# A change to a kernel

A Trainium2 kernel in Tile for eight cores. Each change is traced through the code before it is run; then its result is given, and at the end why.

## The inputs

From the reference program:

~~~python
kernel_name = 'mk_adaln_d1_jaxref_r8_930825'
~~~

The reference program's inputs, by name, type and shape, before any split over the cores:

~~~text
L0_attn_hidden_states: bfloat16 [1, 1024, 512]
L0_attn_wq: bfloat16 [512, 512]
L0_attn_bq: bfloat16 [512]
L0_attn_wk: bfloat16 [512, 512]
L0_attn_bk: bfloat16 [512]
L0_attn_wv: bfloat16 [512, 512]
L0_attn_bv: bfloat16 [512]
L0_attn_wl: bfloat16 [512, 512]
L0_attn_bl: bfloat16 [512]
L0_ffn_gate: bfloat16 [8, 16]
L0_ffn_kernel: bfloat16 [512, 512]
L0_ffn_bias: bfloat16 [512]
L0_ffn_lora_A: bfloat16 [16, 32, 512]
L0_ffn_lora_B: bfloat16 [16, 512, 32]
L0_ffn_lora_A_shared: bfloat16 [32, 512]
L0_ffn_lora_B_shared: bfloat16 [512, 32]
L0_c: bfloat16 [1, 512]
L0_wmod: bfloat16 [512, 3072]
~~~

## The kernel

This version passes the check below.

~~~python
from contextlib import ExitStack
from concourse import bass, mybir, libnrt
from concourse.libnrt import CoreAddress, get_dma_mask_from_physical, logical_to_physical_core_id
BF = mybir.dt.bfloat16
F32 = mybir.dt.float32
ALU = mybir.AluOpType
ACTF = mybir.ActivationFunctionType
AX = mybir.AxisListType
GROUPS = [list(range(8))]
MESH = ("core_a", "core_b", "hbm")
def input_shard_spec():
    return {
        "L0_attn_hidden_states": (None, MESH, None),
        "L0_ffn_gate": (MESH, None),
        "L0_wmod": (None, MESH),
    }
def kernel(tc, ins, outs):
    ins = {k: v[tuple(slice(None) for _ in v.shape)] for k, v in ins.items()}
    with ExitStack() as stack:
        sb = stack.enter_context(tc.sbuf_pool(name="sb", bufs=1))
        banks = {b: stack.enter_context(tc.psum_pool(name="bank" + b, bufs=1)) for b in "ABCDEFGH"}
        stack.enter_context(tc.manual_schedule())
        body(tc, ins, outs[0], sb, banks)
def body(tc, ins, out, sb, banks):
    nc = tc.nc
    V, S, G, PE, SP = nc.vector, nc.scalar, nc.gpsimd, nc.tensor, nc.sync
    qd = [slice(r * 32, (r + 1) * 32) for r in range(4)]
    def t(shape, dt, name):
        return sb.tile(shape, dt, name=name)
    def psum(bank, shape, dt, name):
        return banks[bank].tile(shape, dt, name=name, tag=bank)
    one = nc.const_aps.tensor(1.0, [128, 512], BF)
    S.preload_act_table_set("natural_log_exp_and_others")
    x = t([128, 512], BF, "x")
    c4 = t([128, 4], BF, "c4")
    wm = t([128, 4, 384], BF, "wm")
    w = {n: [t([128, 2, 512], BF, f"w{n}{h}") for h in range(2)] for n in "kqv"}
    kern = t([128, 4, 512], BF, "kern")
    la = t([128, 4, 512], BF, "la")
    lb = t([128, 64, 32], BF, "lb")
    lbs = t([128, 4, 32], BF, "lbs")
    gbc = t([128, 16], BF, "gbc")
    acat = t([128, 512], BF, "acat")
    bcat = t([128, 512], BF, "bcat")
    brow = t([128, 512], BF, "brow")
    def load_w(n, h):
        src = ins["L0_attn_w" + n].rearrange("(c p) i -> p c i", p=128)
        return SP.dma_start(out=w[n][h][:], in_=src[:, 2 * h:2 * h + 2])
    SP.dma_start(out=c4[:], in_=ins["L0_c"][0].rearrange("(p k) -> p k", p=128))
    SP.dma_start(out=wm[:], in_=ins["L0_wmod"].rearrange("(p k) c -> p k c", p=128))
    SP.dma_start(out=gbc[:], in_=ins["L0_ffn_gate"].to_broadcast([128, 16]))
    SP.dma_start(out=x[:], in_=ins["L0_attn_hidden_states"][0])
    load_w("k", 0)
    load_w("k", 1)
    load_w("q", 0)
    V.memset(brow[:], 0.0)
    for i, n in enumerate("kqv"):
        SP.dma_start(out=brow[i:i + 1, :], in_=ins["L0_attn_b" + n][None, :])
    wps = psum("F", [128, 256], F32, "wps")
    def fill(n):
        for _ in range(n):
            PE.matmul(wps[:], one[:, 0:128], one[:, 0:256], start=True, stop=True)
    fill(15)
    ident = t([128, 128], BF, "ident")
    G.memset(ident[:], 0.0)
    G.affine_select(out=ident[:], in_=ident[:], compare_op=ALU.not_equal, fill=1.0, base=0,
                    pattern=[[-1, 128]], channel_multiplier=1)
    qp = t([128, 32, 32], BF, "qp")
    kp = t([128, 32, 32], BF, "kp")
    eps = t([128, 1], F32, "eps")
    nmean = t([128, 128], BF, "nmean")
    s4 = t([128, 4, 32], BF, "s4")
    i32 = t([128, 32], F32, "i32")
    i8 = t([128, 8], F32, "i8")
    m4 = t([128, 4], F32, "m4")
    m16 = t([128, 16], F32, "m16")
    vbd0 = t([128, 2304], BF, "vbd")
    vbd = vbd0[:].rearrange("p (s r t) -> p s r t", s=32, r=4)
    kbd0 = t([128, 4096], BF, "kbd")
    kbd = kbd0[:].rearrange("p (s r t) -> p s r t", s=32, r=4)
    V.memset(eps[:], 1e-5)
    V.memset(s4[:], 0.0)
    V.memset(kp[:, :, 16:32], 0.0)
    V.tensor_reduce(i32[:], ident[:].rearrange("p (r q) -> p q r", q=32), AX.X, ALU.add)
    V.tensor_reduce(m4[:], ident[:].rearrange("p (r q) -> p r q", q=32), AX.X, ALU.add)
    V.tensor_reduce(m16[:], ident[:].rearrange("p (n g) -> p n g", g=8), AX.X, ALU.add)
    V.tensor_reduce(i8[:], ident[:].rearrange("p (n g) -> p g n", g=8), AX.X, ALU.add)
    V.memset(bcat[64:128], 0.0)
    V.memset(acat[64:128], 0.0)
    e4 = t([128, 4], F32, "e4")
    S.activation(e4[:], c4[:], ACTF.Exp, scale=-1.0)
    V.tensor_scalar(e4[:], e4[:], 1.0, None, ALU.add)
    V.reciprocal(e4[:], e4[:])
    V.tensor_tensor(e4[:], e4[:], c4[:], ALU.mult)
    V.tensor_copy(s4[:, :, 0], e4[:])
    V.tensor_tensor(s4[:, :, 1], e4[:], s4[:, :, 0], ALU.subtract)
    S.activation(vbd0[:, 0:2048].rearrange("p (a b) -> p a b", b=512), one.unsqueeze(1).to_broadcast([128, 4, 512]), ACTF.Copy, scale=0.0)
    S.activation(vbd0[:, 2048:2304], one[:, 0:256], ACTF.Copy, scale=0.0)
    V.memset(qp[:, :, 16:32], 0.0)
    pn = t([128, 4], F32, "pn")
    pg = t([128, 1], F32, "pg")
    tmp = t([128, 4, 4], F32, "tmp")
    tmp2 = t([128, 16], F32, "tmp2")
    V.tensor_tensor(tmp[:], gbc[:].rearrange("p (k n) -> p k n", n=4), m4[:].unsqueeze(1).to_broadcast([128, 4, 4]), ALU.mult)
    V.tensor_tensor(tmp2[:], gbc[:], m16[:], ALU.mult)
    V.tensor_reduce(pn[:], tmp[:], AX.X, ALU.add)
    V.tensor_reduce(pg[:], tmp2[:], AX.X, ALU.add)
    mrow_p = psum("A", [96, 128], F32, "mrow_p")
    for k in range(4):
        for c in range(3):
            PE.matmul(mrow_p[c * 32:(c + 1) * 32], s4[:, k], wm[:, k, c * 128:(c + 1) * 128], start=k == 0, stop=k == 3,
                      skip_group_check=True)
    mrow = t([96, 128], BF, "mrow")
    mrow_i = S.activation(mrow[:], mrow_p[:], ACTF.Identity, bias=i32[0:96, 2:3])
    fill(3)
    mall = t([96, 8, 128], BF, "mall")
    def stats(src, name, mid=None):
        st = t([128, 6], F32, "st" + name)
        mv = t([128, 2], F32, "mv" + name)
        rstd = t([128, 1], F32, "rstd" + name)
        V.bn_stats(st[:], src)
        V.bn_aggr(mv[:], st[:])
        S.activation(rstd[:], mv[:, 1:2], ACTF.Ln, bias=eps[:])
        S.activation(rstd[:], rstd[:], ACTF.Exp, scale=-0.5)
        return mv, rstd
    with tc.collective(replica_groups=GROUPS, shared_outs=[mall[:]], sems=1) as cc:
        (rs,) = cc.sems
        inc = cc.remote_dma_broadcast_einops(mall[:], mrow[:], remote_sem=rs, repeat="R p c -> S p R c")
        mv1, rstd1 = stats(x[:], "1")
        cc.wait_inc(rs, inc, acquire=[mall[:]])
    G.memset(kbd0[:].bitcast(F32), 0.0)
    for r in range(4):
        G.memset(vbd[qd[r], :, r, 16], 1.0)
    sync = mybir.DependencyInfo(mybir.DependencyClass.Sync, mybir.DependencyReason.DATA)
    dma = load_w("q", 1)
    tc.add_manual_dep(dma.ins, mrow_i.ins.name, sync, reason="let the exchange go first")
    load_w("v", 0)
    load_w("v", 1)
    SP.dma_start(out=la[:], in_=ins["L0_ffn_lora_A"].rearrange("n r i -> (n r) i").rearrange("(k p) i -> p k i", p=128))
    SP.dma_start(out=acat[32:64, :], in_=ins["L0_ffn_lora_A_shared"])
    SP.dma_start(out=kern[:], in_=ins["L0_ffn_kernel"].rearrange("(k p) o -> p k o", p=128))
    SP.dma_start(out=lbs[:], in_=ins["L0_ffn_lora_B_shared"].rearrange("(p j) r -> p j r", j=4))
    SP.dma_start(out=bcat[64:65, :], in_=ins["L0_ffn_bias"][None, :])
    SP.dma_start(out=lb[:], in_=ins["L0_ffn_lora_B"].rearrange("n (g o) r -> (n g) o r", g=8))
    gsel = t([128, 4, 32], BF, "gsel")
    gsel2 = t([128, 8], BF, "gsel2")
    xh = t([128, 512], BF, "xh")
    sel = t([96, 3, 3], BF, "sel")
    d32 = ident[0:96, 0:96].rearrange("p (c q) -> p c q", q=32)
    V.tensor_tensor(sel[:, 2], d32[:, :, 0], d32[:, :, 1], ALU.add)
    for i in range(2):
        V.tensor_tensor(sel[:, i], sel[:, 2], d32[:, :, 2], ALU.add)
    V.tensor_copy(sel[:, 0, 0:1], sel[:, 2, 0:1])
    V.tensor_copy(sel[:, 1, 2:3], sel[:, 2, 2:3])
    gcol = t([128, 128], BF, "gcol")
    V.memset(gcol[:], 0.0)
    V.tensor_scalar(xh[:], x[:], mv1[:, 0:1], rstd1[:], ALU.subtract, ALU.mult)
    wT = {n: t([128, 4, 512], BF, "wT" + n) for n in "kqv"}
    def transpose_w(n, half, bank, kcs=(0, 1, 2, 3)):
        tp = psum(bank, [128, len(kcs), 2, 128], BF, "tp")
        for i, kc in enumerate(kcs):
            for o in range(2):
                PE.transpose(tp[:, i, o], w[n][half][:, o, kc * 128:(kc + 1) * 128], ident[:])
        dst = wT[n][:].rearrange("p k (h f) -> p k h f", h=2)[:, kcs[0]:kcs[-1] + 1, half]
        return lambda copy: copy(dst, tp[:].rearrange("p k o f -> p k (o f)"))
    transpose_w("k", 0, "B")(S.copy)
    fill(2)
    transpose_w("k", 1, "C", (0, 1))(V.tensor_copy)
    transpose_w("k", 1, "D", (2, 3))(S.copy)
    xt_p = [psum("E", [128, 3, 128], BF, "xt_p"), psum("G", [128, 1, 128], BF, "xt_p")]
    for k in range(4):
        PE.transpose(xt_p[k // 3][:, k % 3], xh[:, k * 128:(k + 1) * 128], ident[:])
    cols_p = psum("A", [128, 24], F32, "cols_p")
    cols = t([128, 24], F32, "cols")
    def columns(rs):
        for r in rs:
            PE.matmul(cols_p[:, 3 * r:3 * r + 3], mall[:, r], sel[:, {1: 0, 2: 1}.get(r % 4, 2)], start=True, stop=True)
    columns((0, 1, 2))
    V.tensor_copy(cols[:, 0:9], cols_p[:, 0:9])
    class Half:
        def __init__(self, n, h, bank):
            self.n, self.cs = n, slice(h * 256, (h + 1) * 256)
            self.p = psum(bank, [128, 256], F32, f"p{n}{h}")
            PE.matmul(self.p[:], ident[:, "kqv".index(n):"kqv".index(n) + 1].to_broadcast([128, 128]), brow[:, self.cs],
                      start=True, stop=False)
        def run(self, lhs, kcs=(0, 1, 3, 2)):
            for kc in kcs:
                PE.matmul(self.p[:], lhs[:, kc], wT[self.n][:, kc, self.cs], start=False, stop=kc == kcs[-1])
    hT = t([128, 4, 128], BF, "hT")
    hTp = t([128, 4, 128], BF, "hTp")
    for k in (0, 1, 2):
        V.tensor_scalar(hT[:, k], xt_p[0][:, k], cols[:, 4 + k:5 + k], cols[:, k:k + 1], ALU.mult, ALU.add)
    for k in (3,):
        S.activation(hT[:, k], xt_p[1][:, 0], ACTF.Identity, scale=cols[:, 4 + k:5 + k], bias=cols[:, k:k + 1])
    for k in range(3):
        G.tensor_scalar(gsel[:, k], i32[:], pn[:, k:k + 1], None, ALU.mult)
    for k in (0, 1, 2, 3):
        G.tensor_copy(hTp[:, k].rearrange("p (c a r) -> p c a r", c=4, a=8),
                      hT[:, k].rearrange("p (r a c) -> p c a r", r=4, a=8))
    evq0 = transpose_w("q", 0, "B")
    kh = [Half("k", 0, "C"), Half("k", 1, "D")]
    columns((3, 4, 5, 6, 7))
    evq0(S.copy)
    sg = t([128, 2, 4], F32, "sg")
    ag = t([128, 2, 4], F32, "ag")
    colb = t([128, 4, 2], BF, "colb")
    graw = cols[:].rearrange("p (j k) -> p j k", k=4)[:, 2:6:3]
    V.tensor_copy(cols[:, 9:24], cols_p[:, 9:24])
    V.tensor_scalar(sg[:], graw, 0.0, 0.5, ALU.is_ge, ALU.subtract)
    V.scalar_tensor_tensor(ag[:], graw, -1.0, graw, ALU.mult, ALU.max)
    V.tensor_copy(colb[:].rearrange("p k j -> p j k"), cols[:, 12:20].rearrange("p (j k) -> p j k", k=4))
    V.scalar_tensor_tensor(gcol[:, 0:8].rearrange("p (j k) -> p j k", k=4), ag[:], 0.25, sg[:], ALU.max, ALU.mult)
    def heads(tile, h):
        return tile[:, h * 16:(h + 1) * 16, 0:16]
    def evac_heads(dst, half, h):
        S.copy(heads(dst, h), half.p[:].rearrange("p (h d) -> p h d", d=16))
    def block_transpose(dst, src, h):
        V.transpose(dst[:, :, h * 16:(h + 1) * 16].rearrange("p s h -> p h s"), src[:, h * 16:(h + 1) * 16])
    kT = t([128, 32, 32], BF, "kT")
    qT = t([128, 32, 32], BF, "qT")
    grow = t([128, 128], BF, "grow")
    def block_diagonal(eng, r, ts=slice(0, 32)):
        eng.tensor_copy(kbd[qd[r], :, r, ts], kT[qd[r], :, ts])
    qh = [Half("q", 0, "H"), None]
    kh[0].run(hT)
    evac_heads(kp, kh[0], 0)
    evq1a = transpose_w("q", 1, "E", (0, 1))
    evq1b = transpose_w("q", 1, "G", (2, 3))
    pv = t([128, 2], BF, "pv")
    evq1a(V.tensor_copy)
    evq1b(S.copy)
    block_transpose(kT, kp, 0)
    block_diagonal(V, 0, slice(0, 16))
    kh[1].run(hT)
    evac_heads(kp, kh[1], 1)
    block_transpose(kT, kp, 1)
    block_diagonal(V, 0, slice(16, 32))
    qh[1] = Half("q", 1, "B")
    qh[0].run(hT)
    evac_heads(qp, qh[0], 0)
    block_transpose(qT, qp, 0)
    G.tensor_scalar(gsel[:, 3], i32[:], pn[:, 3:4], None, ALU.mult)
    for h in range(2):
        for r in (2, 3):
            block_diagonal(G, r, slice(h * 16, (h + 1) * 16))
    G.tensor_scalar(gsel2[:], i8[:], pg[:], None, ALU.mult)
    grow_p = psum("A", [128, 128], BF, "grow_p")
    PE.transpose(grow_p[:], gcol[:], ident[:])
    qh[1].run(hT)
    S.activation(grow[:], grow_p[:], ACTF.Copy, scale=2.0)
    evac_heads(qp, qh[1], 1)
    block_diagonal(V, 1)
    block_transpose(qT, qp, 1)
    V.memset(pv[64:128], 0.0)
    V.memset(pv[64:65, 0:1], 1.0)
    V.memset(nmean[:], -1.0 / (512 * 128))
    evv0 = transpose_w("v", 0, "C")
    def gate_rows(j, bank):
        gp = psum(bank, [128, 512], F32, "gp")
        for k in range(4):
            jk = j * 4 + k
            PE.matmul(gp[:, k * 128:(k + 1) * 128], ident[:, jk:jk + 1].to_broadcast([128, 128]), grow[:], start=True, stop=True)
        gt = t([128, 512], BF, f"gate{j}")
        return gt, lambda: S.copy(gt[:], gp[:])
    gb, evgb = gate_rows(1, "A")
    evv1 = transpose_w("v", 1, "D")
    evv0(S.copy)
    evgb()
    evv1(S.copy)
    kg = t([128, 4, 512], BF, "kg")
    for k in range(4):
        G.tensor_tensor(kg[:, k], kern[:, k], gb[:], ALU.mult)
    vs = t([128, 16, 32], BF, "vs")
    vh = [Half("v", 0, "G"), Half("v", 1, "C")]
    vh[0].run(hTp)
    S.copy(vs[:, :, 0:16], vh[0].p[:].rearrange("p (t d) -> p d t", d=16))
    scs = []
    for b in range(2):
        sc = psum("HB"[b], [128, 4, 4, 32], F32, "sc")
        for a in range(4):
            for c in range(4):
                s32 = (b * 4 + a) * 4 + c
                PE.matmul(sc[c * 32:(c + 1) * 32, a], qT[:, s32], kbd[:, s32], start=a == 0, stop=False,
                          skip_group_check=True)
        scs.append(sc)
    nms = []
    for b in range(2):
        nm = t([128, 16], BF, f"nm{b}")
        V.tensor_reduce(nm[:], scs[b][:].rearrange("p a r t -> p (a r) t"), AX.X, ALU.max, negate=True)
        nms.append(nm)
    Ps = []
    def softmax_exp(b):
        PE.matmul(scs[b][:].rearrange("p a r t -> p (a r) t"), ident[:], nms[b][:].unsqueeze(2).to_broadcast([128, 16, 32]),
                  start=False, stop=True, skip_group_check=True)
        P = t([128, 16, 32], BF, f"P{b}")
        S.activation(P[:], scs[b][:].rearrange("p a r t -> p (a r) t"), ACTF.Exp, scale=0.25)
        Ps.append(P)
    vh[1].run(hTp)
    softmax_exp(0)
    V.tensor_copy(vs[:, :, 16:32], vh[1].p[:].rearrange("p (t d) -> p d t", d=16))
    ga, evga = gate_rows(0, "A")
    softmax_exp(1)
    evga()
    vT = t([128, 32, 16], BF, "vT")
    PT = t([128, 32, 32], BF, "PT")
    V.transpose(vT[:].rearrange("p s d -> p d s"), vs[:])
    V.transpose(PT[:, 0:16], Ps[0][:])
    for r in (3, 2):
        S.copy(vbd[qd[r], :, r, 0:16], vT[qd[r]])
    for r in (0, 1):
        V.tensor_copy(vbd[qd[r], :, r, 0:16], vT[qd[r]])
    V.transpose(PT[:, 16:32], Ps[1][:])
    a_p = psum("E", [32, 512], F32, "a_p")
    for k in range(4):
        PE.matmul(a_p[:], gsel[:, k], la[:, k], start=k == 0, stop=k == 3)
    bs_p = psum("D", [32, 4, 128], BF, "bs_p")
    for j in range(4):
        PE.transpose(bs_p[:, j], lbs[:, j], ident[:])
    S.copy(acat[0:32, :], a_p[:])
    S.copy(bcat[32:64, :].rearrange("r (p j) -> r j p", j=4), bs_p[:])
    bT_p = psum("A", [128, 16, 8], F32, "bT_p")
    for g in range(16):
        PE.matmul(bT_p[:, g], lb[:, 4 * g:4 * g + 4], gsel2[:], start=True, stop=True)
    bv = bcat[0:32, :].rearrange("r (og g c) -> r c g og", og=8, c=4)
    for c in range(4):
        S.copy(bv[:, c], bT_p[qd[c]])
    V.tensor_tensor(bcat[:], bcat[:], gb[:], ALU.mult)
    aT_p = psum("E", [128, 4, 128], BF, "aT_p")
    for k in range(4):
        PE.transpose(aT_p[:, k], acat[:, k * 128:(k + 1) * 128], ident[:])
    aT = t([128, 4, 128], BF, "aT")
    S.copy(aT[:], aT_p[:])
    z_p = psum("G", [128, 512], F32, "z_p")
    u_p = psum("C", [128, 512], F32, "u_p")
    def zu(k):
        PE.matmul(z_p[:], colb[:, k, 0:1].to_broadcast([128, 128]), kg[:, k], start=k == 0, stop=False)
        PE.matmul(u_p[:], colb[:, k, 1:2].to_broadcast([128, 128]), kg[:, k], start=k == 0, stop=False)
    zu(0)
    zu(1)
    p_p = psum("A", [128, 2], F32, "p_p")
    cps = []
    for b in range(2):
        cp = psum("HB"[b], [128, 16, 17], F32, "cp")
        for a in range(4):
            for r in range(4):
                i = (b * 4 + a) * 4 + r
                PE.matmul(cp[r * 32:(r + 1) * 32, a * 4:(a + 1) * 4], PT[:, i], vbd[:, i, :, 0:17], start=True, stop=True,
                          skip_group_check=True)
        cps.append(cp)
    for k in range(4):
        PE.matmul(p_p[:], aT[:, k], colb[:, k], start=k == 0, stop=k == 3)
    S.copy(pv[0:64], p_p[0:64])
    zu(2)
    zu(3)
    cx = t([128, 16, 32], BF, "cx")
    for b in range(2):
        ri = t([128, 16], F32, f"ri{b}")
        V.reciprocal(ri[:], cps[b][:, :, 16])
        V.tensor_tensor(cx[:, :, b * 16:(b + 1) * 16].rearrange("p d s -> p s d"), cps[b][:, :, 0:16],
                        ri[:].unsqueeze(2).to_broadcast([128, 16, 16]), ALU.mult)
    cT = t([128, 32, 16], BF, "cT")
    V.transpose(cT[:].rearrange("p h d -> p d h"), cx[:])
    w2s = t([128, 4, 512], BF, "w2s")
    PE.matmul(z_p[:], pv[:, 0:1].to_broadcast([128, 128]), bcat[:], start=False, stop=True)
    PE.matmul(u_p[:], pv[:, 1:2].to_broadcast([128, 128]), bcat[:], start=False, stop=True)
    z = t([128, 512], F32, "z")
    S.copy(z[:], z_p[:])
    for k in range(4):
        w2p = psum("DAED"[k], [128, 512], F32, "w2p")
        PE.matmul(w2p[:], ident[:], kg[:, k], start=True, stop=False)
        PE.matmul(w2p[:], acat[:, k * 128:(k + 1) * 128], bcat[:], start=False, stop=True)
        S.activation(w2s[:, k], w2p[:], ACTF.Copy, scale=cols[:, 16 + k:17 + k])
    u = t([128, 512], BF, "u")
    S.copy(u[:], u_p[:])
    xz = t([128, 512], F32, "xz")
    G.tensor_tensor(xz[:], z[:], x[:], ALU.add)
    cg = t([128, 512], BF, "cg")
    x2 = t([128, 512], BF, "x2")
    V.tensor_tensor(cg[:], cT[:].rearrange("p h d -> p (h d)"), ga[:], ALU.mult)
    V.tensor_tensor(x2[:], cg[:], x[:], ALU.add)
    xt2 = psum("H", [128, 4, 128], BF, "xt2")
    for k in range(4):
        PE.transpose(xt2[:, k], x2[:, k * 128:(k + 1) * 128], ident[:])
    x2T = t([128, 4, 128], BF, "x2T")
    S.copy(x2T[:], xt2[:])
    mean_p = psum("B", [128, 128], F32, "mean_p")
    for k in range(4):
        PE.matmul(mean_p[:], nmean[:], x2T[:, k], start=k == 0, stop=k == 3)
    mrow2 = t([128, 128], BF, "mrow2")
    mv2, rstd2 = stats(x2[:], "2")
    S.copy(mrow2[:], mean_p[:])
    x2z = t([128, 512], F32, "x2z")
    V.tensor_tensor(x2z[:], cg[:], xz[:], ALU.add)
    mine = [t([128, 256], BF, f"mine{h}") for h in range(2)]
    for h in range(2):
        cs = slice(h * 256, (h + 1) * 256)
        f_p = psum("EG"[h], [128, 256], F32, "f_p")
        for kc in range(4):
            PE.matmul(f_p[:], x2T[:, kc], w2s[:, kc, cs], start=kc == 0, stop=False)
        PE.matmul(f_p[:], mrow2[:], u[:, cs], start=False, stop=True)
        V.scalar_tensor_tensor(mine[h][:], f_p[:], rstd2[:], x2z[:, cs], ALU.mult, ALU.add)
    gather = [kbd0[:, h * 2048:h * 2048 + 1792].rearrange("p (r f) -> p r f", r=7) for h in range(2)]
    pieces = [(0, slice(0, 32)), (0, slice(32, 64)), (0, slice(64, 128)), (1, slice(0, 64)), (1, slice(64, 128))]
    with tc.collective(replica_groups=GROUPS, shared_outs=gather, sems=len(pieces)) as cc:
        for arm in tc.SwitchCoreId(engines=[mybir.EngineType.Pool], n=128):
            rank = arm.logical % 8
            phys = [logical_to_physical_core_id(arm.logical - rank + r, 0) for r in range(8)]
            masks = [0] + [get_dma_mask_from_physical(phys[r], phys[0]) for r in range(1, 8)]
            if rank == 0:
                cc.wait_entry_barrier(synchronizes=gather)
                for (h, q), sem in zip(pieces, cc.sems):
                    cc.wait_inc(sem, sum(m.bit_count() for m in masks), acquire=[gather[h][q]])
            else:
                peer = CoreAddress.from_physical(phys[0])
                for (h, q), sem in zip(pieces, cc.sems):
                    cc.remote_dma(gather[h][q, rank - 1], mine[h][q], remote_sem=sem, pid=peer.pnc,
                                  routing_id=peer.rid, dma_engine_mask=masks[rank])
    dst = out[0, 128:, :].rearrange("(r p) f -> p r f", p=128)
    for h in range(2):
        S.dma_start(out=out[0, 0:128, h * 256:(h + 1) * 256], in_=mine[h][:])
    for h, q in pieces:
        SP.dma_start(out=dst[q, :, h * 256:(h + 1) * 256], in_=gather[h][q])
~~~

## The check

Each version is built for the chip and then run in the instruction-level simulator with its race detector on. The run must end, and the outputs must be finite and agree with the reference within bounds. A version can fail by a data race, a semaphore race, a deadlock, NaN or inf, wrong values, a read of memory that it has not written, or a refusal by the build. The simulator fills memory that was never written with NaN and refuses most reads of bytes that still belong to an earlier tile. Tile gives a tile its slot at its first write; tiles of one tag take their slots in the order in which the code first writes them, while other ready work may be reordered; a deadlock over slots is found when the kernel is built. The race detector takes semaphore waits and drains, with what follows from them, as order. Queue order serves between TensorE's matmuls and transposes, except in the row-tile case below; on another engine it does not order a compute instruction's write after an earlier compute instruction's read, whatever the distance. It also counts as data races, when nothing orders them, two engines on one PSUM bank and 32-partition quadrant, reads included; two matmuls from different row tiles of one tiling mode into one bank and quadrant; and two Pool instructions in which different Q7 cores both read or both write the same 16 partitions, the cores being counted from each operand's start partition. A wait on an engine's compute instruction covers its earlier compute instructions. Most reads of SBUF or PSUM bytes last written under another tensor's name are refused, padding included.

## Change 1, to the kernel above

~~~diff
--- before.py
+++ after.py
@@ -38,7 +38,7 @@
     kern = t([128, 4, 512], BF, "kern")
     la = t([128, 4, 512], BF, "la")
     lb = t([128, 64, 32], BF, "lb")
-    lbs = t([128, 4, 32], BF, "lbs")
+    lbs = t([64, 16, 32], BF, "lbs")
     gbc = t([128, 16], BF, "gbc")
     acat = t([128, 512], BF, "acat")
     bcat = t([128, 512], BF, "bcat")
@@ -97,6 +97,9 @@
     S.activation(vbd0[:, 0:2048].rearrange("p (a b) -> p a b", b=512), one.unsqueeze(1).to_broadcast([128, 4, 512]), ACTF.Copy, scale=0.0)
     S.activation(vbd0[:, 2048:2304], one[:, 0:256], ACTF.Copy, scale=0.0)
     V.memset(qp[:, :, 16:32], 0.0)
+    pv = t([128, 2], BF, "pv")
+    V.memset(pv[64:128], 0.0)
+    V.memset(pv[64:65, 0:1], 1.0)
     pn = t([128, 4], F32, "pn")
     pg = t([128, 1], F32, "pg")
     tmp = t([128, 4, 4], F32, "tmp")
@@ -139,7 +142,7 @@
     SP.dma_start(out=la[:], in_=ins["L0_ffn_lora_A"].rearrange("n r i -> (n r) i").rearrange("(k p) i -> p k i", p=128))
     SP.dma_start(out=acat[32:64, :], in_=ins["L0_ffn_lora_A_shared"])
     SP.dma_start(out=kern[:], in_=ins["L0_ffn_kernel"].rearrange("(k p) o -> p k o", p=128))
-    SP.dma_start(out=lbs[:], in_=ins["L0_ffn_lora_B_shared"].rearrange("(p j) r -> p j r", j=4))
+    SP.dma_start(out=lbs[32:64], in_=ins["L0_ffn_lora_B_shared"].rearrange("(p j) r -> p j r", j=16))
     SP.dma_start(out=bcat[64:65, :], in_=ins["L0_ffn_bias"][None, :])
     SP.dma_start(out=lb[:], in_=ins["L0_ffn_lora_B"].rearrange("n (g o) r -> (n g) o r", g=8))
     gsel = t([128, 4, 32], BF, "gsel")
@@ -226,7 +229,9 @@
     evac_heads(kp, kh[0], 0)
     evq1a = transpose_w("q", 1, "E", (0, 1))
     evq1b = transpose_w("q", 1, "G", (2, 3))
-    pv = t([128, 2], BF, "pv")
+    aT = t([128, 4, 128], BF, "aT")
+    zu = t([128, 512], BF, "zu")
+    V.memset(aT[:, :, 64:128], 0.0)
     evq1a(V.tensor_copy)
     evq1b(S.copy)
     block_transpose(kT, kp, 0)
@@ -251,9 +256,10 @@
     evac_heads(qp, qh[1], 1)
     block_diagonal(V, 1)
     block_transpose(qT, qp, 1)
-    V.memset(pv[64:128], 0.0)
-    V.memset(pv[64:65, 0:1], 1.0)
-    V.memset(nmean[:], -1.0 / (512 * 128))
+    V.memset(zu[:], 0.0)
+    V.memset(nmean[:], 0.0)
+    V.memset(nmean[:, 1:2], -1.0 / 512)
+    V.transpose(bcat[32:64, :].rearrange("r (p j) -> r j p", j=16), lbs[32:64])
     evv0 = transpose_w("v", 0, "C")
     def gate_rows(j, bank):
         gp = psum(bank, [128, 512], F32, "gp")
@@ -270,10 +276,17 @@
     kg = t([128, 4, 512], BF, "kg")
     for k in range(4):
         G.tensor_tensor(kg[:, k], kern[:, k], gb[:], ALU.mult)
+    ga, evga = gate_rows(0, "E")
+    a_p = psum("A", [32, 512], F32, "a_p")
+    def lora_a(ks):
+        for k in ks:
+            PE.matmul(a_p[:], gsel[:, k], la[:, k], start=k == 0, stop=k == 3)
+    lora_a((0,))
     vs = t([128, 16, 32], BF, "vs")
     vh = [Half("v", 0, "G"), Half("v", 1, "C")]
     vh[0].run(hTp)
     S.copy(vs[:, :, 0:16], vh[0].p[:].rearrange("p (t d) -> p d t", d=16))
+    evga()
     scs = []
     for b in range(2):
         sc = psum("HB"[b], [128, 4, 4, 32], F32, "sc")
@@ -298,46 +311,34 @@
     vh[1].run(hTp)
     softmax_exp(0)
     V.tensor_copy(vs[:, :, 16:32], vh[1].p[:].rearrange("p (t d) -> p d t", d=16))
-    ga, evga = gate_rows(0, "A")
     softmax_exp(1)
-    evga()
     vT = t([128, 32, 16], BF, "vT")
     PT = t([128, 32, 32], BF, "PT")
     V.transpose(vT[:].rearrange("p s d -> p d s"), vs[:])
     V.transpose(PT[:, 0:16], Ps[0][:])
-    for r in (3, 2):
-        S.copy(vbd[qd[r], :, r, 0:16], vT[qd[r]])
-    for r in (0, 1):
+    S.copy(vbd[qd[3], :, 3, 0:16], vT[qd[3]])
+    for r in (0, 1, 2):
         V.tensor_copy(vbd[qd[r], :, r, 0:16], vT[qd[r]])
     V.transpose(PT[:, 16:32], Ps[1][:])
-    a_p = psum("E", [32, 512], F32, "a_p")
-    for k in range(4):
-        PE.matmul(a_p[:], gsel[:, k], la[:, k], start=k == 0, stop=k == 3)
-    bs_p = psum("D", [32, 4, 128], BF, "bs_p")
-    for j in range(4):
-        PE.transpose(bs_p[:, j], lbs[:, j], ident[:])
+    lora_a((1, 2, 3))
     S.copy(acat[0:32, :], a_p[:])
-    S.copy(bcat[32:64, :].rearrange("r (p j) -> r j p", j=4), bs_p[:])
-    bT_p = psum("A", [128, 16, 8], F32, "bT_p")
+    bT_p = psum("D", [128, 16, 8], F32, "bT_p")
     for g in range(16):
         PE.matmul(bT_p[:, g], lb[:, 4 * g:4 * g + 4], gsel2[:], start=True, stop=True)
     bv = bcat[0:32, :].rearrange("r (og g c) -> r c g og", og=8, c=4)
     for c in range(4):
         S.copy(bv[:, c], bT_p[qd[c]])
     V.tensor_tensor(bcat[:], bcat[:], gb[:], ALU.mult)
+    zu_p = psum("G", [2, 512], F32, "zu_p")
+    def zu_part(ks):
+        for k in ks:
+            PE.matmul(zu_p[:], colb[:, k], kg[:, k], start=k == 0, stop=False)
+    zu_part((0, 1, 2))
     aT_p = psum("E", [128, 4, 128], BF, "aT_p")
     for k in range(4):
         PE.transpose(aT_p[:, k], acat[:, k * 128:(k + 1) * 128], ident[:])
-    aT = t([128, 4, 128], BF, "aT")
-    S.copy(aT[:], aT_p[:])
-    z_p = psum("G", [128, 512], F32, "z_p")
-    u_p = psum("C", [128, 512], F32, "u_p")
-    def zu(k):
-        PE.matmul(z_p[:], colb[:, k, 0:1].to_broadcast([128, 128]), kg[:, k], start=k == 0, stop=False)
-        PE.matmul(u_p[:], colb[:, k, 1:2].to_broadcast([128, 128]), kg[:, k], start=k == 0, stop=False)
-    zu(0)
-    zu(1)
-    p_p = psum("A", [128, 2], F32, "p_p")
+    S.copy(aT[:, :, 0:64], aT_p[:, :, 0:64])
+    p_p = psum("C", [128, 2], F32, "p_p")
     cps = []
     for b in range(2):
         cp = psum("HB"[b], [128, 16, 17], F32, "cp")
@@ -347,11 +348,25 @@
                 PE.matmul(cp[r * 32:(r + 1) * 32, a * 4:(a + 1) * 4], PT[:, i], vbd[:, i, :, 0:17], start=True, stop=True,
                           skip_group_check=True)
         cps.append(cp)
+    w2s = t([128, 4, 512], BF, "w2s")
+    def merge(k, bank):
+        w2p = psum(bank, [128, 512], F32, "w2p")
+        PE.matmul(w2p[:], ident[:], kg[:, k], start=True, stop=False)
+        PE.matmul(w2p[:], acat[:, k * 128:(k + 1) * 128], bcat[:], start=False, stop=True)
+        S.activation(w2s[:, k], w2p[:], ACTF.Copy, scale=cols[:, 16 + k:17 + k])
     for k in range(4):
         PE.matmul(p_p[:], aT[:, k], colb[:, k], start=k == 0, stop=k == 3)
     S.copy(pv[0:64], p_p[0:64])
-    zu(2)
-    zu(3)
+    merge(0, "D")
+    zu_part((3,))
+    PE.matmul(zu_p[:], pv[:], bcat[:], start=False, stop=True)
+    merge(1, "E")
+    S.copy(zu[0:2], zu_p[:])
+    merge(2, "A")
+    merge(3, "D")
+    xz_p = psum("C", [128, 512], F32, "xz_p")
+    PE.matmul(xz_p[:], ident[:], x[:], start=True, stop=False)
+    PE.matmul(xz_p[:], ident[:, 0:1].to_broadcast([128, 128]), zu[:], start=False, stop=True)
     cx = t([128, 16, 32], BF, "cx")
     for b in range(2):
         ri = t([128, 16], F32, f"ri{b}")
@@ -360,20 +375,6 @@
                         ri[:].unsqueeze(2).to_broadcast([128, 16, 16]), ALU.mult)
     cT = t([128, 32, 16], BF, "cT")
     V.transpose(cT[:].rearrange("p h d -> p d h"), cx[:])
-    w2s = t([128, 4, 512], BF, "w2s")
-    PE.matmul(z_p[:], pv[:, 0:1].to_broadcast([128, 128]), bcat[:], start=False, stop=True)
-    PE.matmul(u_p[:], pv[:, 1:2].to_broadcast([128, 128]), bcat[:], start=False, stop=True)
-    z = t([128, 512], F32, "z")
-    S.copy(z[:], z_p[:])
-    for k in range(4):
-        w2p = psum("DAED"[k], [128, 512], F32, "w2p")
-        PE.matmul(w2p[:], ident[:], kg[:, k], start=True, stop=False)
-        PE.matmul(w2p[:], acat[:, k * 128:(k + 1) * 128], bcat[:], start=False, stop=True)
-        S.activation(w2s[:, k], w2p[:], ACTF.Copy, scale=cols[:, 16 + k:17 + k])
-    u = t([128, 512], BF, "u")
-    S.copy(u[:], u_p[:])
-    xz = t([128, 512], F32, "xz")
-    G.tensor_tensor(xz[:], z[:], x[:], ALU.add)
     cg = t([128, 512], BF, "cg")
     x2 = t([128, 512], BF, "x2")
     V.tensor_tensor(cg[:], cT[:].rearrange("p h d -> p (h d)"), ga[:], ALU.mult)
@@ -390,14 +391,14 @@
     mv2, rstd2 = stats(x2[:], "2")
     S.copy(mrow2[:], mean_p[:])
     x2z = t([128, 512], F32, "x2z")
-    V.tensor_tensor(x2z[:], cg[:], xz[:], ALU.add)
+    V.tensor_tensor(x2z[:], cg[:], xz_p[:], ALU.add)
     mine = [t([128, 256], BF, f"mine{h}") for h in range(2)]
     for h in range(2):
         cs = slice(h * 256, (h + 1) * 256)
         f_p = psum("EG"[h], [128, 256], F32, "f_p")
         for kc in range(4):
             PE.matmul(f_p[:], x2T[:, kc], w2s[:, kc, cs], start=kc == 0, stop=False)
-        PE.matmul(f_p[:], mrow2[:], u[:, cs], start=False, stop=True)
+        PE.matmul(f_p[:], mrow2[:], zu[:, cs], start=False, stop=True)
         V.scalar_tensor_tensor(mine[h][:], f_p[:], rstd2[:], x2z[:, cs], ALU.mult, ALU.add)
     gather = [kbd0[:, h * 2048:h * 2048 + 1792].rearrange("p (r f) -> p r f", r=7) for h in range(2)]
     pieces = [(0, slice(0, 32)), (0, slice(32, 64)), (0, slice(64, 128)), (1, slice(0, 64)), (1, slice(64, 128))]
~~~

### Trace

1. Hunks in order.
   - `lbs` becomes `[64, 16, 32]`.
   - `pv` and its two memsets move up.
   - The `lbs` DMA fills rows 32:64 with j=16.
   - `aT` and a new `zu` tile appear, with `V.memset(aT[:, :, 64:128], 0.0)`.
   - `zu` is zeroed, `nmean` gets one non-zero column, and a `V.transpose` writes `bcat[32:64]`.
   - `gate_rows(0)` moves to bank E and earlier. `a_p` moves to A and is split 1+3.
   - Copies into `vbd` go S for r=3 and V for 0..2. `bs_p` goes away, `bT_p` moves to D, and `zu_p` `[2,512]` takes G.
   - `aT` copies 64 columns, and `p_p` moves to C.
   - `merge` on D, E, A, D replaces the `w2p` loop. `xz_p` takes C.
   - `z`, `u`, `xz` and the Pool add go. `x2z` reads `xz_p`, and the last `f_p` matmul reads `zu`.

2. Does the shared B land in the right place? The source has 512 rows; j=16 gives p = 0..31, so `lbs[32+p, j, r]` = B[16p+j, r]. The vector transpose works on 32x32 blocks, one per j: out[r, j, p] = in[p, j, r]. The output view `"r (p j) -> r j p"` puts it at column 16p+j of row 32+r. First: j=0, p=0 gives column 0. Middle: j=5, p=10 gives 165. Last: j=15, p=31 gives 511. Rows 0:32 of `lbs` are never written; is any read? Only `lbs[32:64]` is read. The strided form matches `vT`, whose inner step is also 16 elements, and input and output both begin at partition 32. Both are bf16 in SBUF, legal for VectorE.

3. Are all rows of `bcat` written before `V.tensor_tensor(bcat[:], bcat[:], gb[:], ALU.mult)`? Rows 0:32 come from the four `bv` copies, 32:64 from the transpose, 64 from the bias DMA, and 65:127 from the early memset. The multiply stands after all of them in the code, so Tile records those dependencies. Complete.

4. `aT`: rows 64:128 of `acat` are zero by `V.memset(acat[64:128], 0.0)`, so columns 64:128 of each transpose are zero. The memset of `aT` supplies the same zeros and the S copy supplies 0:64. The `p_p` matmul reads 128 columns, all written. `pv` has 0:64 from `p_p`, 64:128 zero, and (64,0)=1, as before; only the place of the memsets changed.

5. Does `zu_p` compute what `z_p` and `u_p` did? `colb[:, k]` is `[128,2]` as stationary, giving rows z and u over `kg[:, k]`. The k trips are 0 (start), 1, 2, later 3, then `PE.matmul(zu_p[:], pv[:], bcat[:], start=False, stop=True)`. Column 0 of `pv` adds the bias row, column 1 does not, as in the two old matmuls. Only `zu_p` lives in bank G, so no other start clears its bits: the Trainium skill's PSUM page states a first matmul clears the whole bank on the quadrants written, and G sees one start in that span.

6. Rows of `zu`: 0 holds z, 1 holds u, 2..127 are zero from `V.memset(zu[:], 0.0)`. `nmean` is zero but for column 1, -1/512, exact in bf16. So `mean_p` row 1 is minus the mean and the other rows are 0. The matmul `mrow2` against `zu[:, cs]` gives -mean(t)·u(f). Row 0 of `mrow2` is zero, so z is not mixed in. The old form summed 128 copies of mean/128, the same value.

7. `xz_p`: identity against `x` gives x; `ident[:, 0:1]` broadcast picks `zu` row 0, giving x + z on all 128 rows. z is now rounded to bf16 before the add. Is that too coarse? The result `mine` is itself bf16, so the added error is of the output's own rounding size unless z far exceeds the output. No line suggests that. `x2z` has one PSUM input and one SBUF input, which the PSUM page of the Trainium skill allows to VectorE.

8. Bank slots: can any first write wait on a later instruction?
   - A: `grow_p`, gate 1, `a_p`, `w2p` k=2. `evgb()` precedes `lora_a((0,))`; `S.copy(acat[0:32, :], a_p[:])` precedes `merge(2)`.
   - C: `tp` v0, `vh[1]`, `p_p`, `xz_p`. The V copy of `vs` and then `S.copy(pv[0:64], ...)` free it in turn.
   - D: `tp` v1, `bT_p`, `w2p` 0, `w2p` 3. `evv1`, four `bv` copies, and the `merge(0)` activation precede.
   - E: `tp` q1, gate 0, `aT_p`, `w2p` 1, `f_p`. `evq1a`, `evga`, the `aT` copy and the activation precede.
   - G: `tp` q1, `vh[0]`, `zu_p`, `f_p`. `evq1b`, the `vs` copy and the `zu` copy precede.
   Each release is earlier in the code.

9. Is there a cycle between PE and S in the tail? PE: `p_p`, merge 0, zu k=3, zu final (needs the `pv` copy), merge 1, 2, 3, then `xz_p`. S: `pv`, activation 0, activation 1, `zu` copy, activation 2, activation 3. merge 3 needs activation 0; activation 1 needs merge 1, after the zu final; the second `xz_p` matmul needs the `zu` copy. Every edge points forward.

10. `lora_a((0,))` leaves `a_p` open across the scores. The intervening matmuls use G, C, H and B only; A is untouched. `gsel[:, 0]` is written on Pool and `la` by a DMA, both earlier. `gsel[:, 3]`, read in the second part, was also written earlier.

11. The V copies for r = 0..2 and S for r = 3 write different partitions; the Pool ones-column 16 and the earlier zero fill precede in code. Quadrant starts of input and output agree.

12. Removing the Pool add: did the exchange rely on it for order? The buffers `gather` alias `kbd0`, last read by the score matmuls; the collective's own `shared_outs=gather` names those buffers. The `remote_dma` reads `mine`, tracked from its V writer. Nothing hung on `xz` but `x2z`.

13. Names and space: `zu` as a function is gone, replaced by `zu_part`; `pv`, `aT` and `w2s` are each made once. SBUF gains 768 B in `lbs` and 1024 B in `zu` and loses 5120 B.

14. No step produced a fault. The riskiest access is the reading of all 128 rows of `zu` by two matmuls, closed by `V.memset(zu[:], 0.0)` before the S copy; the transposed `bcat[32:64]` is next, closed by the index count in step 2. The forecast is a pass, with the bf16 z the small remaining doubt.

Verdict before the run: it passes the check (chance of passing: 89 in 100).

### Result

The version passed the check.

## Why change 1 passed

A near version read memory that it had not written, or went out of bounds:

~~~text
concourse.bass_interp.WorkerFailure: Worker process crashed during simulation: 1 (exit code 1), 2 (exit code 1), 3 (exit code 1), 4 (exit code 1), 5 (exit code 1), 6 (exit code 1), 7 (exit code 1), 8 (exit code 1)
Worker 1 raised RuntimeError: Attempt to read data for sbuf tensor pv_370 (id: 63) accessed memory that's potentially conflicting with
- pv_203 (line 29, id: 36)
(The other workers' errors are in this exception's `raised`, and on stderr.)
~~~

From that version to this one:

~~~diff
--- before.py
+++ after.py
@@ -230,5 +230,4 @@
     evq1a = transpose_w("q", 1, "E", (0, 1))
     evq1b = transpose_w("q", 1, "G", (2, 3))
-    pv = t([128, 2], BF, "pv")
     aT = t([128, 4, 128], BF, "aT")
     zu = t([128, 512], BF, "zu")
~~~

The easiest place to break was `pv`. `PE.matmul(zu_p[:], pv[:], bcat[:], start=False, stop=True)` reads all 128 partitions, but the late `S.copy(pv[0:64], p_p[0:64])` fills only half. The constants in 64:128 come from `V.memset(pv[64:128], 0.0)` and `V.memset(pv[64:65, 0:1], 1.0)`, now issued early. They count only if one tile stands for `pv` throughout. The moved `pv = t([128, 2], BF, "pv")` precedes both memsets, and the old one is removed, so memsets, copy and matmul share one tile.

The near version differs by that single line: it kept the old allocation after the early memsets. The Python name then meant a second tile of the same name in a `bufs=1` pool. The copy wrote its rows 0:64, while rows 64:128 still held the first tile's writes. The message says so: a read of `pv_370` conflicts with `pv_203`. The reading instruction is not named; it is likely the `zu_p` matmul, the only reader of `pv`.

The deciding rule is stated in the check: most reads of bytes last written under another tensor's name are refused. Here the message applies it. What the near version would compute on a chip is not run.

The other risks close in the code: `V.memset(zu[:], 0.0)` covers rows 2:128, and the bank reuse points forward.

The trace in hindsight. Step 13 decided it, with "`pv`, `aT` and `w2s` are each made once"; step 4 adds that `pv` holds 0:64 from `p_p` and its constants above. Neither weighed what a second `pv` allocation would do, and step 14 ranked `zu` as riskiest instead.

Step 14 is false in "the reading of all 128 rows of `zu` by two matmuls": three matmuls read it, one into `xz_p` over 512 columns and one per half `h` into `f_p` over 256. The memset still covers all three.

The byte counts recount: 768 and 1024 gained, 2048 + 1024 + 2048 = 5120 lost. The result settles, for the test's inputs, step 7's doubt about `z` rounded to bf16, and the slot order of steps 8 and 9.

To carry over. When a change moves a tile's allocation and early writes upward, check that the old allocation of that name is removed: a second one leaves those early writes under another tensor's name, and most later reads across them are refused.
